# A change to a kernel

A Trainium2 kernel in raw Bass. Each change is traced through the code before it is run; then its result is given, and at the end why.

## The inputs

From the reference program:

~~~python
kernel_name = 'mk_sandwich_d1_jaxref_r4_c9ff54'
~~~

The reference program's inputs, by name, type and shape:

~~~text
L0_attn_x: float32 [8, 512, 256]
L0_attn_in_proj_w: float32 [512, 256]
L0_attn_conv_w: float32 [512, 4]
L0_attn_x_proj_w: float32 [33, 512]
L0_attn_dt_proj_w: float32 [512, 1]
L0_attn_dt_proj_b: float32 [512]
L0_attn_A_log: float32 [512, 16]
L0_attn_D: float32 [512]
L0_attn_out_proj_w: float32 [256, 512]
L0_attn_norm_w: float32 [256]
L0_attn_norm_b: float32 [256]
L0_ffn_gate_w: float32 [256, 8]
L0_ffn_sh_gate: float32 [256, 512]
L0_ffn_sh_up: float32 [256, 512]
L0_ffn_sh_down: float32 [512, 256]
L0_ffn_rt_gate: float32 [8, 256, 512]
L0_ffn_rt_up: float32 [8, 256, 512]
L0_ffn_rt_down: float32 [8, 512, 256]
~~~

## The kernel

This version passes the check below. Parts that the changes do not touch are left out, as marked.

~~~python
from contextlib import ExitStack
import numpy as np
import concourse.bass as bass
from concourse import mybir
from concourse.alu_op_type import AluOpType as ALU
F32 = mybir.dt.float32
BF16 = mybir.dt.bfloat16
I32 = mybir.dt.int32
U32 = mybir.dt.uint32
ACT = mybir.ActivationFunctionType
AX = mybir.AxisListType
P = 128
EPS = 1e-5
HALF_ROOT = float(np.sqrt(0.5))
LN_MARGIN = 2e-9
def build(nc, x, winT, conv_w, xprojT, dt_w, dt_b, A_log, D, woutT, norm_w, norm_b,
          gate_w, sh_gate, sh_up, sh_down, rt_gate, rt_up, rt_down, out):
    NB, L, DIM = x.shape
    DIN = winT.shape[1]
    N = A_log.shape[1]
    TAPS = conv_w.shape[1]
    KC = DIM // P
    C = DIN // P
    J = L // P
    NT = NB * J
    TOK = NB * L
    E, _, FF = rt_gate.shape
# ... lines 28 to 34 stand in the diff
    xn_d = nc.dram_tensor("xn_rows", (TOK, DIM), F32).ap()
    xnT_d = nc.dram_tensor("xn_columns", (NB, P, KC * L), F32).ap()
    xs_d = nc.dram_tensor("slot_in", (SLOT_TILES * P, DIM), F32).ap()
    y_d = nc.dram_tensor("slot_out", (SLOT_TILES * P, DIM), F32).ap()
    ctx = ExitStack()
    with ctx:
        def sb(name, shape, dt=F32, where=ctx):
            return where.enter_context(nc.sbuf_tensor(name, shape, dt))
        def sem(name):
            return ctx.enter_context(nc.semaphore(name))
# ... lines 45 to 50 stand in the diff
        mone = sb("mone", [P, 1])
        zrow = sb("zrow", [P, DIM])
        carrier = sb("carrier", [P, 1])
        A = ExitStack()
        ctx.enter_context(A)
        win = sb("win", [P, KC, DIN], where=A)
        cw = sb("cw", [P, C, TAPS], where=A)
        xp = sb("xp", [P, C, 1 + G3], where=A)
        w_dt = sb("w_dt", [P, C, P], where=A)
        w_bc = sb("w_bc", [P, C, 4, G3], where=A)
        dtw = sb("dtw", [P, C], where=A)
        dtb = sb("dtb", [P, C], where=A)
        alog = sb("alog", [P, C, N], where=A)
        aneg = sb("aneg", [P, C, N], where=A)
        dcol = sb("dcol", [P, C], where=A)
        wout = sb("wout", [P, C, DIM], where=A)
        nw = sb("nw", [P, KC], where=A)
        nb_ = sb("nb", [P, KC], where=A)
# ... lines 69 to 90 stand in the diff
        xnTb = sb("xnTb", [P, KC, L], where=A)
        bst = [sb(f"bst{i}", [P, J, 6], where=A) for i in range(4)]
        mv = [sb(f"mv{i}", [P, J, 2], where=A) for i in range(4)]
        lnv = [sb(f"lnv{i}", [P, J], where=A) for i in range(4)]
        rstd = [sb(f"rstd{i}", [P, J], where=A) for i in range(4)]
        nmr = [sb(f"nmr{i}", [P, J], where=A) for i in range(4)]
# ... lines 97 to 100 left out
        wg = sb("wg", [P, E, KC, FF], where=WG)
        WG.close()
        HALF = NT // 2
        fx1 = sb("fx1", [P, HALF, DIM], where=M)
        sb("wg_rest", [P, E * KC * FF - HALF * DIM], where=M)
        wu = sb("wu", [P, E, KC, FF], where=M)
        wd = sb("wd", [P, E, FC, DIM], where=M)
        SH = ExitStack()
        ctx.enter_context(SH)
        shg = sb("shg", [P, KC, FF], where=SH)
        shu = sb("shu", [P, KC, FF], where=SH)
        shd = sb("shd", [P, FC, DIM], where=SH)
        xg = [sb("xg0", [P, KC, L], where=SH)]
        SH.close()
        fx0 = sb("fx0", [P, HALF, DIM], where=M)
        ysh = sb("ysh", [P, NT, DIM], where=M)
        sg = [sb(f"sg{i}", [P, FF], where=M) for i in range(2)]
        xg.append(sb("xg1", [P, KC, L], where=M))
        xsl = [sb(f"xsl{i}", [P, DIM], where=M) for i in range(2)]
        xsT = [sb(f"xsT{i}", [P, KC, P], where=M) for i in range(2)]
        MS = ExitStack()
        ctx.enter_context(MS)
        actS = [sb(f"actS{i}", [P, FC, L], where=MS) for i in range(2)]
# ... lines 124 to 149 left out
        xrow = [sb(f"xrow{i}", [P, J, DIM], where=R) for i in range(2)]
# ... lines 151 to 159 left out
        aexp = sem("aexp")
        zeroed = sem("zeroed")
        x_loaded = sem("x_loaded")
# ... lines 163 to 169 stand in the diff
        weighted = sem("weighted")
        summed = sem("summed")
        vf = sem("vector_front_chain")
        vb = sem("vector_back_chain")
        sf = sem("scalar_chain")
# ... lines 175 to 183 left out
        xh_ready = sem("xh_ready")
        dtin_ready = sem("dtin_ready")
        proj_ready = sem("proj_ready")
        z_done = sem("z_done")
        sq_ready = sem("sq_ready")
        soft_ready = sem("soft_ready")
# ... lines 190 to 196 stand in the diff
        x1_normed = sem("x1_normed")
        x1_ready = sem("x1_ready")
        xn_ready = sem("xn_ready")
# ... lines 200 to 205 left out
        xnT_kept = sem("xnT_kept")
# ... lines 207 to 257 left out
        def _(sp):
# ... lines 259 to 274 left out
            sp.dma_start(xs_d.rearrange("(t p) c -> p t c", p=P),
                         zrow[:].unsqueeze(1).broadcast_to([P, SLOT_TILES, DIM])).then_inc(slots_zeroed, 16)
# ... lines 277 to 312 left out
            for b in range(2, NB):
                sp.wait_ge(scattered[b % 2], 16 * J * (b // 2))
# ... lines 315 to 321 left out
            def load_residual(dst, h):
                for g in range(NB // 2):
                    rows = slice((h * NB // 2 + g) * J, (h * NB // 2 + g + 1) * J)
                    sp.dma_start(dst[:, g * J:(g + 1) * J, :], x1t_v[:, rows, :]).then_inc(f_loaded[h], 16)
            sp.wait_ge(s_down, 2 * NB)
            load_residual(fx0, 0)
            with sp.Fori(0, SLOT_TILES - 4, 2) as s:
# ... lines 329 to 341 left out
            for h, src in enumerate((fx0, fx1)):
                with sp.Fori(h * NQ // 2, (h + 1) * NQ // 2 - 1, 2) as q:
# ... lines 344 to 348 left out
        def _(pool):
            nc.gpsimd.memset(zrow[:], 0.0).then_inc(zeroed, 1)
            nc.gpsimd.memset(ident[:], 0.0).then_inc(ident_made, 1)
# ... lines 352 to 384 stand in the diff
            pool.wait_ge(xn_stored, 16 * NB)
            nc.gpsimd.iota(iotaEi[:], pattern=[[1, E]], base=-E, channel_multiplier=0)
            nc.gpsimd.iota(iotaJi[:], pattern=[[1, SLOT_TILES]], base=0, channel_multiplier=0)
# ... lines 388 to 396 left out
            for b in range(NB):
                pool.wait_ge(xrow_loaded[b % 2], 16 * (b // 2 + 1))
                nc.gpsimd.tensor_tensor(xrow[b % 2][:], xrow[b % 2][:],
                                        score[:, b * J:(b + 1) * J].unsqueeze(2).broadcast_to([P, J, DIM]),
                                        ALU.mult).then_inc(xrow_scaled, 1)
                pool.wait_ge(xrow_scaled, b + 1)
                for j in range(J):
                    t = b * J + j
# ... lines 405 to 418 left out
        def _(act):
# ... lines 420 to 423 left out
            nc.scalar.activation(alog[:], alog[:], ACT.Exp).then_inc(aexp, 1)
            act.wait_ge(setup, 1)
            def inv_std(i, b):
                act.wait_ge(mv_ready[i], b + 1)
                nc.scalar.activation(lnv[i][:], mv[i][:, :, 1], ACT.Ln, bias=epsc[:]).then_inc(rs_ready[i], 1)
                act.wait_ge(rs_ready[i], 2 * b + 1)
                nc.scalar.activation(rstd[i][:], lnv[i][:], ACT.Exp, scale=-0.5).then_inc(rs_ready[i], 1)
            def normed(i, b, dst, src):
                act.wait_ge(mv_ready[i], b + 1)
                nc.scalar.activation(lnv[i][:], mv[i][:, :, 1], ACT.Ln, bias=epsc[:])
                nc.scalar.activation(nmr[i][:], mv[i][:, :, 0], ACT.Identity, scale=-1.0).then_inc(rs_ready[i], 1)
                act.wait_ge(rs_ready[i], 3 * b + 1)
                nc.scalar.activation(rstd[i][:], lnv[i][:], ACT.Exp, scale=-0.5).then_inc(rs_ready[i], 1)
                act.wait_ge(rs_ready[i], 3 * b + 2)
                for j in range(J):
                    last = nc.scalar.activation(nmr[i][:, j:j + 1], nmr[i][:, j:j + 1], ACT.Identity,
                                                scale=rstd[i][:, j:j + 1])
                last.then_inc(rs_ready[i], 1)
                act.wait_ge(rs_ready[i], 3 * b + 3)
                for j in range(J):
# ... lines 444 to 458 stand in the diff
                            act.wait_ge(inproj_ready, C * f)
# ... lines 460 to 480 stand in the diff
                        last = nc.scalar.activation(acc[:, c], psF[:], ACT.Identity,
                                                    scale=dtw[:, c:c + 1], bias=dtb[:, c:c + 1])
# ... lines 483 to 560 stand in the diff
                u = g * FC + c
                act.wait_ge(s_up, u + 1)
                if not (isinstance(u, int) and u < 2):
                    act.wait_ge(s_act, u - 1)
                nc.scalar.activation(sg[c % 2][:], psY[:, c % 2], ACT.Silu).then_inc(s_silu, 1)
            def sh_keep(g):
                for h in range(2):
                    act.wait_ge(s_down, 2 * g + h + 1)
                    nc.scalar.activation(ysh[:, bass.ds(g * J + 2 * h, 2), :].rearrange("p a c -> p (a c)"),
                                         (psF, psG)[h][:], ACT.Identity).then_inc(s_kept, 1)
# ... lines 571 to 581 left out
            with act.Fori(2, NB - 3, 2) as g:
# ... lines 583 to 592 left out
            def rt_silu(s, i):
# ... lines 594 to 596 left out
                nc.scalar.activation(sg[i][:], psY[:, i], ACT.Silu).then_inc(r_silu, 1)
            def rt_out(s, i):
# ... lines 599 to 601 left out
                nc.scalar.activation(yo[i][:], (psF, psG)[i][:, 0:DIM], ACT.Identity).then_inc(yo_ready, 1)
# ... lines 603 to 610 left out
            with act.Fori(2, SLOT_TILES - 2, 2) as s:
# ... lines 612 to 620 left out
            def fin(q, i):
                act.wait_ge(f_mv, q + 1)
                nc.scalar.activation(fln[i][:], fmv[i][:, :, 1], ACT.Ln, bias=epsc[:])
                nc.scalar.activation(fnm[i][:], fmv[i][:, :, 0], ACT.Identity, scale=-1.0).then_inc(f_rs, 1)
                act.wait_ge(f_rs, 3 * q + 1)
                nc.scalar.activation(frs[i][:], fln[i][:], ACT.Exp, scale=-0.5).then_inc(f_rs, 1)
                act.wait_ge(f_rs, 3 * q + 2)
                for h in range(2):
                    last = nc.scalar.activation(fnm[i][:, h:h + 1], fnm[i][:, h:h + 1], ACT.Identity,
                                                scale=frs[i][:, h:h + 1])
                last.then_inc(f_rs, 1)
                act.wait_ge(f_rs, 3 * q + 3)
                for h in range(2):
                    last = nc.scalar.activation(fy[i][:, h, :], fy[i][:, h, :], ACT.Identity,
                                                scale=frs[i][:, h:h + 1], bias=fnm[i][:, h:h + 1])
                last.then_inc(f_normed, 1)
            with act.Fori(0, NT // 2 - FRING + 1, FRING) as q:
                for i in range(FRING):
                    fin(q + i, i)
        VF_PER = 10
        VB_PER = 2
        @block.vector
# ... lines 643 to 649 stand in the diff
            for g in range(4):
                nc.vector.tensor_copy(w_bc[:, :, g, :], xp[:, :, 1:1 + G3])
            dve.wait_ge(ident_made, 2)
            nc.vector.tensor_tensor(sel_f[:], ident[:, 0:G3], ident[:, 64:64 + G3], ALU.add).then_inc(vf, 1)
            dve.wait_ge(vf, 1)
            nc.vector.tensor_tensor(sel[:], sel_f[:], ident[:, 96:96 + G3], ALU.add)
            dve.wait_ge(aexp, 1)
            nc.vector.tensor_scalar(aneg[:], alog[:], -1.0, None, ALU.mult).then_inc(setup, 1)
            VF0 = 1
            class Chain:
                def __init__(self, s, per, base):
                    self.s, self.per, self.base, self.n = s, per, base, 0
                def link(self, b, ins):
                    self.n += 1
                    ins.then_inc(self.s, 1)
                    dve.wait_ge(self.s, b * self.per + self.base + (self.n - 1) % self.per + 1)
            cf = Chain(vf, VF_PER, VF0)
            cb = Chain(vb, VB_PER, 0)
            def stats(i, chain, b, src):
                for j in range(J):
                    last = nc.vector.bn_stats(out=bst[i][:, j, :], in_=src[:, j, :])
                chain.link(b, last)
                nc.vector.memset(carrier[:], 0.0)
                for j in range(J):
                    last = nc.vector.bn_aggr(out=mv[i][:, j, :], in_=bst[i][:, j, :])
                last.then_inc(mv_ready[i], 1)
            def normed(i, b, dst, src):
                dve.wait_ge(rs_ready[i], 2 * (b + 1))
                dve.wait_ge(mv_ready[i], b + 1)
                for j in range(J):
                    last = nc.vector.tensor_scalar(dst[:, j, :], src[:, j, :], mv[i][:, j, 0:1],
                                                   rstd[i][:, j:j + 1], ALU.subtract, ALU.mult)
                return last
            def front(f, par, slot_):
                first = isinstance(f, int) and f == 0
                if slot_ == 1:
                    dve.wait_ge(x_loaded, 16 * (f + 1))
                    stats(0, cf, f, xin)
                if slot_ == 3:
# ... lines 689 to 696 stand in the diff
                            last = nc.vector.scalar_tensor_tensor(
                                out=acc[:, c, s:L], in0=sq[:, c, 0:L - s],
                                scalar=cw[:, c, TAPS - 1 - s:TAPS - s], in1=acc[:, c, s:L],
                                op0=ALU.mult, op1=ALU.add)
                            if s == TAPS - 1:
# ... lines 702 to 708 stand in the diff
                    cf.link(f, last)
                    nc.vector.tensor_copy(parts[par][64:P], rest[64:P]).then_inc(parts_ready, 1)
# ... lines 711 to 733 stand in the diff
                                                       (psF, psG)[h][:],
                                                       h0[par][:, 2 * h:2 * h + 2].rearrange("p a c -> p (a c)"),
                                                       ALU.add)
# ... lines 737 to 750 stand in the diff
            def beside(i, par, do_front, do_back, d):
                if do_back:
                    back(i - 1, 1 - par, d)
# ... lines 754 to 787 stand in the diff
                ins.then_inc(rc, 1)
                dve.wait_ge(rc, rn[0])
            def bt(a):
                return a.unsqueeze(2).broadcast_to([P, NT, E])
            def be(a):
                return a.unsqueeze(1).broadcast_to([P, NT, E])
# ... lines 794 to 797 left out
            link(nc.vector.tensor_copy(iotaE[:], iotaEi[:]))
            nc.vector.tensor_reduce(out=mx[:], in_=logits[:], axis=AX.X, op=ALU.max).then_inc(mx_ready, 1)
            dve.wait_ge(mx_ready, 1)
            link(nc.vector.tensor_tensor(q[:], logits[:], bt(mx[:]), ALU.is_equal))
            link(nc.vector.tensor_tensor(q[:], q[:], be(iotaE[:]), ALU.mult))
            link(nc.vector.tensor_reduce(out=mn[:], in_=q[:], axis=AX.X, op=ALU.min))
            nc.vector.tensor_tensor(oh[:], be(iotaE[:]), bt(mn[:]), ALU.is_equal).then_inc(oh_ready, 1)
            def sh_act(g, gp, c):
                u = g * FC + c
                dve.wait_ge(s_silu, u + 1)
                if c == 0 and not (isinstance(g, int) and g < 2):
                    dve.wait_ge(s_down, 2 * (g - 1))
                nc.vector.tensor_tensor(actS[gp][:, c], sg[c % 2][:], psY[:, 2 + c % 2], ALU.mult).then_inc(s_act, 1)
# ... lines 811 to 813 left out
            link(nc.vector.tensor_copy(cnt[:].rearrange("p t e -> p (t e)"), psC[:, 0:NT * E]))
            for e in range(E):
                last = nc.vector.tensor_tensor_scan(incl[:, :, e], onesT[:], cnt[:, :, e], 0.0, ALU.mult, ALU.add)
            link(last)
            link(nc.vector.tensor_tensor(q[:].rearrange("p t e -> p (t e)"), psB[:, 0:NT * E],
                                         incl[:].rearrange("p t e -> p (t e)"), ALU.add))
            link(nc.vector.tensor_tensor(q[:], q[:], cnt[:], ALU.subtract))
            link(nc.vector.tensor_scalar(ti[:], incl[:, NT - 1, :], float(P - 1), None, ALU.add))
# ... lines 822 to 840 left out
            def copy_xsT(s, i):
# ... lines 842 to 844 left out
                nc.vector.tensor_copy(xsT[i][:].rearrange("p k t -> p (k t)"), psB[:, 0:KC * P]).then_inc(xsT_copied, 1)
            def rt_act(s, i):
# ... lines 847 to 849 left out
                nc.vector.tensor_tensor(actN[i][:], sg[i][:], psY[:, 2 + i], ALU.mult).then_inc(r_act, 1)
            def copy_actT(s, i):
# ... lines 852 to 854 left out
                nc.vector.tensor_copy(actT[i][:].rearrange("p k t -> p (k t)"), psC[:]).then_inc(actT_copied, 1)
# ... lines 856 to 875 left out
            def fin_sum(q, i):
                dve.wait_ge(gathered[i], (32 // FRING) * (q - i) + 32)
                nc.vector.tensor_tensor(fy[i][:], fy[i][:], ysh[:, bass.ds(2 * q, 2), :], ALU.add).then_inc(f_chain, 1)
# ... lines 879 to 887 left out
            def fin_out(q, i, dst, first):
                dve.wait_ge(f_normed, q + 1)
                pair = dst[:, bass.ds(2 * (q - first), 2), :]
                nc.vector.tensor_tensor(pair, fy[i][:], pair, ALU.add).then_inc(f_ready, 1)
# ... lines 892 to 903 left out
        def _(pe):
# ... lines 905 to 907 left out
            def bcast_row(dst, par, r):
                return nc.tensor.matmul(dst[:], sel[:, r:r + 1].broadcast_to([P, P]), parts[par][:],
# ... lines 910 to 916 stand in the diff
                        pe.wait_ge(parts_ready, 2 * f)
                    if not (isinstance(f, int) and f < 2):
                        pe.wait_ge(ao_done, f - 1)
                    for k in range(KC):
                        for j in range(J):
# ... lines 922 to 959 stand in the diff
                    else:
                        pe.wait_ge(z_done, fronts + 1)
                        pe.wait_ge(parts_ready, 2 * (fronts + 1))
                    for k in range(KC):
                        for j in range(J):
# ... lines 965 to 1014 stand in the diff
                    pe.wait_ge(xg_loaded[i], 8 * (g - i) + 16)
                if not (isinstance(u, int) and u < 2):
                    pe.wait_ge(s_act, u - 1)
                for w, bank in ((shg, psY[:, c % 2]), (shu, psY[:, 2 + c % 2])):
                    for k in range(KC):
# ... lines 1020 to 1026 stand in the diff
            pe.wait_ge(oh_ready, 1)
            oh = rt["oh"][:].rearrange("p t e -> p (t e)")
            nc.tensor.matmul(psB[:, 0:NT * E], upper[:], oh, start=True, stop=True).then_inc(rank_ready, 1)
            nc.tensor.matmul(psC[:, 0:NT * E], ones[:], oh, start=True, stop=True).then_inc(rank_ready, 1)
            def sh_down_(g, gp):
                pe.wait_ge(s_act, (g + 1) * FC)
                for j in range(J):
                    if j % 2 == 0 and not (isinstance(g, int) and g == 0):
                        pe.wait_ge(s_kept, 2 * g + j // 2 - 1)
                    for c in range(FC):
                        last = nc.tensor.matmul((psF, psG)[j // 2][:, (j % 2) * DIM:(j % 2 + 1) * DIM],
# ... lines 1038 to 1044 left out
            with pe.Fori(2, NB - 1, 2) as g:
# ... lines 1046 to 1050 left out
            def xsT_(s, i):
                pe.wait_ge(xsl_loaded[i], 8 * (s - i) + 16)
                if not (isinstance(s, int) and s == 0):
                    pe.wait_ge(xsT_copied, s)
                for k in range(KC):
                    last = nc.tensor.transpose(psB[:, k * P:(k + 1) * P], xsl[i][:, k * P:(k + 1) * P], ident[:])
# ... lines 1057 to 1144 left out
~~~

## The check

Each version is built for the chip and then run in the instruction-level simulator with its race detector on. The run must end, and the outputs must be finite and agree with the reference within bounds. A version can fail by a data race, a semaphore race, a deadlock, NaN or inf, wrong values, a read of memory that it has not written, or a refusal by the build. The simulator fills memory that was never written with NaN and refuses most reads of bytes that still belong to an earlier tile.

## Change 1, to the kernel above

~~~diff
--- before.py
+++ after.py
@@ -28,7 +28,14 @@
     FC = FF // P
     SLOT_TILES = (TOK + E * (P - 1)) // P
     CL = C * L
-    RING = 4
+    H = 2
+    CH = C // H
+    Q = H * N
+    RD = 4
+    RS = 8
+    SUM_LAG = 3
+    AHEAD = 3
+    C_FROM = 21
     FRING = 8
     G3 = 2 * N
     x1_d = nc.dram_tensor("x1_rows", (TOK, DIM), F32).ap()
@@ -45,6 +52,7 @@
         ps = [ctx.enter_context(nc.psum_tensor(f"bank{i}", [P, 512], F32)) for i in range(4, 8)]
         psY = ctx.enter_context(nc.psum_tensor("psY", [P, C, L], F32))
         psB, psC, psF, psG = ps
+        psX = psY[:, CH:C]
         ident = sb("ident", [P, P])
         logits = sb("logits", [P, NT, E])
         epsc = sb("epsc", [P, 1])
@@ -69,22 +77,23 @@
         gw = sb("gw", [P, KC, E], where=A)
         sel_f = sb("sel_f", [P, G3], where=A)
         sel = sb("sel", [P, G3], BF16, where=A)
-        decay = [sb(f"decay{i}", [P, C, L], where=A) for i in range(RING)]
-        st = [sb(f"state{i}", [P, C, L], where=A) for i in range(RING)]
+        decay = [sb(f"decay{i}", [P, CH, L], where=A) for i in range(RD)]
+        st = [sb(f"state{i}", [P, CH, L], where=A) for i in range(RS)]
         dt = [sb(f"dt{i}", [P, C, L], where=A) for i in range(2)]
         xh = [sb(f"xh{i}", [P, C, L], where=A) for i in range(2)]
         acc = sb("acc", [P, C, L], where=A)
         tmp = sb("tmp", [P, C, L], where=A)
+        sq = sb("sq", [P, C, L], where=A)
         yv = sb("yv", [P, C, L], where=A)
-        sq = sb("sq", [P, C, L], where=A)
-        bbc = [sb(f"bbc{i}", [P, L], where=A) for i in range(RING)]
+        cbc = sb("cbc", [P, N, L], where=A)
         parts = [sb(f"parts{i}", [P, L], BF16, where=A) for i in range(2)]
         rest = sb("rest", [P, L], where=A)
         xin = sb("xin", [P, J, DIM], where=A)
         xres = sb("xres", [P, J, DIM], where=A)
         h0 = [sb(f"h0_{i}", [P, J, DIM], where=A) for i in range(2)]
-        h1 = sb("h1", [P, J, DIM], where=A)
-        hT = sb("hT", [P, KC, L], where=A)
+        lt = sb("lt", [P, C, L], where=A)
+        h1 = lt[:, 0:C // 2].rearrange("p c (j d) -> p (c j) d", d=DIM)
+        hT = lt[:, C // 2:C]
         ao = sb("ao", [P, J, DIM], where=A)
         x1 = sb("x1", [P, J, DIM], where=A)
         xn = sb("xn", [P, J, DIM], where=A)
@@ -163,7 +172,7 @@
         xres_loaded = sem("xres_loaded")
         b_bcast = sem("b_bcast")
         c_bcast = sem("c_bcast")
-        b_copied = sem("b_copied")
+        c_copied = sem("c_copied")
         decay_ready = sem("decay_ready")
         bx_ready = sem("bx_ready")
         scanned = sem("scanned")
@@ -190,7 +199,7 @@
         loss_ready = sem("loss_ready")
         parts_ready = sem("parts_ready")
         dt_ready = sem("dt_ready")
-        yv_done = sem("yv_done")
+        y_kept = sem("y_kept")
         ys_ready = sem("ys_ready")
         oproj_ready = sem("oproj_ready")
         ao_done = sem("ao_done")
@@ -352,33 +361,29 @@
             pool.wait_ge(ident_made, 1)
             nc.gpsimd.affine_select(out=ident[:], in_=ident[:], compare_op=ALU.not_equal, fill=1.0, base=0,
                                     pattern=[[-1, P]], channel_multiplier=1).then_inc(ident_made, 1)
-            def input_step(b, par, d):
-                n = b * N + d
-                if d == 0:
-                    pool.wait_ge(xh_ready, b + 1)
-                pool.wait_ge(b_copied, n + 1)
-                if not (isinstance(n, int) and n < RING):
-                    pool.wait_ge(summed, n - RING + 1)
-                nc.gpsimd.tensor_tensor(st[d % RING][:], xh[par][:],
-                                        bbc[d % RING][:].unsqueeze(1).broadcast_to([P, C, L]),
-                                        ALU.mult).then_inc(bx_ready, 1)
+            def weigh(i, q):
+                h, n = divmod(q, N)
+                k = i * Q + q
+                if h == 0:
+                    pool.wait_ge(c_copied, i * N + n + 1)
+                pool.wait_ge(scanned, k + 1)
+                w = st[q % RS]
+                nc.gpsimd.tensor_tensor(w[:], w[:], cbc[:, n].unsqueeze(1).broadcast_to([P, CH, L]),
+                                        ALU.mult).then_inc(weighted, 1)
             def loss(f, par):
                 pool.wait_ge(soft_ready, f + 1)
-                nc.gpsimd.tensor_tensor(yv[:], yv[:], dt[par][:], ALU.subtract).then_inc(loss_ready, 1)
-            def front_loss(i, par, d):
-                if d == N - 2:
-                    loss(i + 1, 1 - par)
+                nc.gpsimd.tensor_tensor(lt[:], lt[:], dt[par][:], ALU.subtract).then_inc(loss_ready, 1)
+            def iteration(i, par, do_front):
+                for q in range(Q):
+                    weigh(i, q)
+                    if do_front and q == 24:
+                        loss(i + 1, 1 - par)
             loss(0, 0)
-            for d in range(N):
-                input_step(0, 0, d)
-                front_loss(0, 0, d)
-            with pool.Fori(1, NB - 2, 2) as b:
-                for q in range(2):
-                    for d in range(N):
-                        input_step(b + q, (1 + q) % 2, d)
-                        front_loss(b + q, (1 + q) % 2, d)
-            for d in range(N):
-                input_step(NB - 1, 1, d)
+            iteration(0, 0, True)
+            with pool.Fori(1, NB - 2, 2) as i:
+                iteration(i, 1, True)
+                iteration(i + 1, 0, True)
+            iteration(NB - 1, 1, False)
             pool.wait_ge(xnT_kept, 16 * NB)
             pool.wait_ge(logit_kept, NB)
             pool.wait_ge(x1_stored, 16 * NB)
@@ -444,15 +449,16 @@
                     last = nc.scalar.activation(dst[:, j, :], src[:, j, :], ACT.Identity,
                                                 scale=rstd[i][:, j:j + 1], bias=nmr[i][:, j:j + 1])
                 return last
-            def front(f, par, slot_):
+            def front(f, par, q):
                 first = isinstance(f, int) and f == 0
-                if slot_ == 2:
+                if q == 2:
                     inv_std(0, f)
-                if slot_ == 4:
+                if q == 6:
                     if not first:
                         act.wait_ge(h1T_ready, KC * f)
+                        act.wait_ge(dt_ready, f)
                     normed(1, f, h1, h0[par]).then_inc(h1_ready, 1)
-                if slot_ == 5:
+                if q == 10:
                     for k in range(KC):
                         act.wait_ge(h1T_ready, KC * f + k + 1)
                         if k == 0 and not first:
@@ -460,21 +466,21 @@
                         last = nc.scalar.activation(hT[:, k], (psF, psG)[k][:], ACT.Identity,
                                                     scale=nw[:, k:k + 1], bias=nb_[:, k:k + 1])
                     last.then_inc(hT_ready, 1)
-                if slot_ in (6, 7):
-                    for c in (0, 1) if slot_ == 6 else (2, 3):
+                if q in (12, 14):
+                    for c in (0, 1) if q == 12 else (2, 3):
                         act.wait_ge(inproj_ready, C * f + c + 1)
                         if c == 0 and not first:
                             act.wait_ge(dt_ready, f)
                         nc.scalar.activation(acc[:, c], (psF, psG)[c % 2][:], ACT.Identity,
                                              scale=cw[:, c, TAPS - 1:TAPS])
                         nc.scalar.activation(sq[:, c], (psF, psG)[c % 2][:], ACT.Identity).then_inc(tap_done, 1)
-                if slot_ == 9:
+                if q == 17:
                     act.wait_ge(conv_done, C * (f + 1))
                     if not (isinstance(f, int) and f < 2):
-                        act.wait_ge(yv_done, f - 1)
+                        act.wait_ge(y_kept, H * (f - 1))
                     nc.scalar.activation(xh[par][:], acc[:], ACT.Silu).then_inc(xh_ready, 1)
                     ln_exp_tables()
-                if slot_ == 10:
+                if q == 20:
                     act.wait_ge(dtin_ready, f + 1)
                     act.wait_ge(xh_ready, f + 1)
                     for c in range(C):
@@ -483,78 +489,86 @@
                     last.then_inc(z_done, 1)
                     act.wait_ge(z_done, f + 1)
                     nc.scalar.activation(tmp[:], acc[:], ACT.Abs).then_inc(sf, 1)
-                if slot_ == 11:
+                if q == 21:
                     act.wait_ge(sf, 4 * f + 1)
                     nc.scalar.activation(tmp[:], tmp[:], ACT.Exp, scale=-1.0).then_inc(sf, 1)
-                if slot_ == 12:
+                if q == 22:
                     act.wait_ge(sf, 4 * f + 2)
-                    if not (isinstance(f, int) and f < 2):
-                        act.wait_ge(oproj_ready, 2 * f - 2)
-                    nc.scalar.activation(yv[:], tmp[:], ACT.Identity, bias=1.0).then_inc(sf, 1)
+                    nc.scalar.activation(lt[:], tmp[:], ACT.Identity, bias=1.0).then_inc(sf, 1)
                     act.wait_ge(sf, 4 * f + 3)
-                    nc.scalar.activation(yv[:], yv[:], ACT.Identity, bias=mone[:]).then_inc(sf, 1)
+                    nc.scalar.activation(lt[:], lt[:], ACT.Identity, bias=mone[:]).then_inc(sf, 1)
+                if q == 23:
                     act.wait_ge(sf, 4 * f + 4)
-                    nc.scalar.activation(dt[par][:], yv[:], ACT.Ln, bias=1.0).then_inc(soft_ready, 1)
+                    nc.scalar.activation(dt[par][:], lt[:], ACT.Ln, bias=1.0).then_inc(soft_ready, 1)
                     nc.scalar.activation(sq[:], tmp[:], ACT.Square, scale=HALF_ROOT).then_inc(sq_ready, 1)
-            def back(b, slot_):
-                if slot_ == 1:
-                    act.wait_ge(yv_done, b + 1)
+            def back(b, q):
+                if q == 4:
+                    act.wait_ge(y_kept, H * (b + 1))
                     nc.scalar.activation(yv[:], yv[:], ACT.Silu).then_inc(ys_ready, 1)
                     ln_exp_tables()
-                if slot_ == 8:
+                if q == 10:
                     act.wait_ge(xres_loaded, 16 * (b + 1))
                     normed(2, b, x1, ao).then_inc(x1_normed, 1)
-                if slot_ == 13:
+                if q == 15:
                     normed(3, b, xn, x1).then_inc(xn_ready, 1)
-                if slot_ == 14:
+                if q == 23:
                     for k in range(KC):
                         act.wait_ge(xnT_ready, KC * b + k + 1)
                         last = nc.scalar.activation(xnTb[:, k], (psF, psG)[k][:], ACT.Identity)
                     last.then_inc(xnT_copied, 1)
-            def copy_b(n, r):
-                act.wait_ge(b_bcast, n + 1)
-                if not (isinstance(n, int) and n < RING):
-                    act.wait_ge(bx_ready, n - RING + 1)
-                nc.scalar.activation(bbc[r][:], psB[:], ACT.Identity).then_inc(b_copied, 1)
-            def decays(n, par, d):
-                if not (isinstance(n, int) and n < RING):
-                    act.wait_ge(scanned, n - RING + 1)
-                for c in range(C):
-                    e = nc.scalar.activation(decay[d % RING][:, c, 1:L], dt[par][:, c, 1:L], ACT.Exp,
-                                             scale=aneg[:, c, d:d + 1])
+            def keep_c(b, n):
+                act.wait_ge(c_bcast, b * N + n + 1)
+                if not (isinstance(b, int) and b == 0):
+                    act.wait_ge(weighted, (b - 1) * Q + N + n + 1)
+                nc.scalar.activation(cbc[:, n], psC[:], ACT.Identity).then_inc(c_copied, 1)
+            def decays(k, par, q):
+                h, n = divmod(q, N)
+                if not (isinstance(k, int) and k < RD):
+                    act.wait_ge(scanned, k - RD + 1)
+                for c in range(CH):
+                    e = nc.scalar.activation(decay[q % RD][:, c, 1:L], dt[par][:, h * CH + c, 1:L], ACT.Exp,
+                                             scale=aneg[:, h * CH + c, n:n + 1])
                 e.then_inc(decay_ready, 1)
             def iteration(i, par, do_front, do_back, last):
-                for d in range(N):
-                    n = i * N + d
-                    if d == N - 1 and not last:
-                        act.wait_ge(dt_ready, i + 2)
-                    if not (last and d == N - 1):
-                        decays(n + 1, par if d < N - 1 else 1 - par, (d + 1) % N)
-                    if not (last and d >= N - 2):
-                        copy_b(n + 2, (d + 2) % RING)
+                for q in range(Q):
+                    ahead = q + AHEAD
+                    if ahead < Q:
+                        decays(i * Q + ahead, par, ahead)
+                    elif not last:
+                        if ahead == Q:
+                            act.wait_ge(dt_ready, i + 2)
+                        decays(i * Q + ahead, 1 - par, ahead - Q)
+                    if not do_back:
+                        if q + 2 < N:
+                            keep_c(i, q + 2)
+                    elif q + Q - C_FROM - 1 < N:
+                        keep_c(i, q + Q - C_FROM - 1)
+                    if do_front and q > C_FROM:
+                        keep_c(i + 1, q - C_FROM - 1)
                     if do_back:
-                        back(i - 1, d)
+                        back(i - 1, q)
                     if do_front:
-                        front(i + 1, 1 - par, d)
-            for s in range(N):
-                front(0, 0, s)
-            copy_b(0, 0)
-            copy_b(1, 1)
+                        front(i + 1, 1 - par, q)
+            for q in range(Q):
+                front(0, 0, q)
+            keep_c(0, 0)
+            keep_c(0, 1)
             act.wait_ge(dt_ready, 1)
-            decays(0, 0, 0)
+            for q in range(AHEAD):
+                decays(q, 0, q)
             iteration(0, 0, True, False, False)
             with act.Fori(1, NB - 2, 2) as i:
                 iteration(i, 1, True, True, False)
                 iteration(i + 1, 0, True, True, False)
             iteration(NB - 1, 1, False, True, True)
-            for s in range(2):
-                back(NB - 1, s)
+            for q in range(10):
+                back(NB - 1, q)
             for dst, src in ((shg, sh_gate), (shu, sh_up), (shd, sh_down)):
                 act.dma_start(dst[:], src.rearrange("(k p) n -> p k n", p=P)).then_inc(sh_loaded, 16)
             act.wait_ge(xnT_kept, 16 * (NB - 1))
             act.dma_start(xg[0][:].rearrange("p k t -> p (k t)"), xnT_d[0]).then_inc(xg_loaded[0], 16)
-            for s in range(2, N):
-                back(NB - 1, s)
+            for q in range(10, Q):
+                back(NB - 1, q)
             act.wait_ge(mx_ready, 1)
             nc.scalar.activation(score[:], mx[:], ACT.Sigmoid).then_inc(score_ready, 1)
             def sh_silu(g, c):
@@ -643,7 +657,7 @@
         def _(dve):
             nc.vector.memset(epsc[:], EPS)
             nc.vector.memset(mone[:], -1.0)
-            for i in range(RING):
+            for i in range(RD):
                 nc.vector.memset(decay[i][:], 0.0)
             dve.wait_ge(consts, 16 * NCONST)
             nc.vector.tensor_copy(w_dt[:], xp[:, :, 0:1].broadcast_to([P, C, P]))
@@ -689,8 +703,8 @@
                     normed(0, f, h0[par], xin).then_inc(h0_ready, 1)
                     dve.wait_ge(h0_ready, f + 1)
                     stats(1, cf, f, h0[par])
-                if slot_ in (7, 8):
-                    pair = (0, 1) if slot_ == 7 else (2, 3)
+                if slot_ in (13, 15):
+                    pair = (0, 1) if slot_ == 13 else (2, 3)
                     dve.wait_ge(tap_done, C * f + pair[1] + 1)
                     for s in range(1, TAPS):
                         for c in pair:
@@ -702,7 +716,7 @@
                                 last.then_inc(conv_done, 1)
                         if s < TAPS - 1:
                             cf.link(f, last)
-                if slot_ == 12:
+                if slot_ == 19:
                     dve.wait_ge(proj_ready, f + 1)
                     cf.link(f, nc.vector.tensor_copy(parts[par][:], psG[:]))
                     last = nc.vector.tensor_tensor(rest[64:P], psG[64:P, :], parts[par][64:P], ALU.subtract)
@@ -711,23 +725,25 @@
                     dve.wait_ge(parts_ready, 2 * f + 1)
                     nc.vector.tensor_tensor(parts[par][96:P], rest[96:P], parts[par][96:P],
                                             ALU.subtract).then_inc(parts_ready, 1)
-                if slot_ == 14:
+                if slot_ == 26:
                     dve.wait_ge(loss_ready, f + 1)
                     dve.wait_ge(sq_ready, f + 1)
-                    cf.link(f, nc.vector.scalar_tensor_tensor(out=yv[:], in0=yv[:], scalar=LN_MARGIN, in1=sq[:],
+                    cf.link(f, nc.vector.scalar_tensor_tensor(out=lt[:], in0=lt[:], scalar=LN_MARGIN, in1=sq[:],
                                                               op0=ALU.add, op1=ALU.min))
-                    cf.link(f, nc.vector.tensor_tensor(tmp[:], tmp[:], yv[:], ALU.subtract))
+                    cf.link(f, nc.vector.tensor_tensor(tmp[:], tmp[:], lt[:], ALU.subtract))
                     nc.vector.scalar_tensor_tensor(out=dt[par][:], in0=acc[:], scalar=0.0, in1=tmp[:],
                                                    op0=ALU.max, op1=ALU.add).then_inc(dt_ready, 1)
+            def keep_y(b, h, par):
+                dve.wait_ge(summed, b * Q + (h + 1) * N)
+                if h == 0 and not (isinstance(b, int) and b == 0):
+                    dve.wait_ge(oproj_ready, 2 * b)
+                for c in range(CH):
+                    last = nc.vector.scalar_tensor_tensor(out=yv[:, h * CH + c], in0=xh[par][:, h * CH + c],
+                                                          scalar=dcol[:, h * CH + c:h * CH + c + 1], in1=psY[:, c],
+                                                          op0=ALU.mult, op1=ALU.add)
+                last.then_inc(y_kept, 1)
             def back(b, par, slot_):
-                if slot_ == 0:
-                    dve.wait_ge(summed, N * (b + 1))
-                    for c in range(C):
-                        last = nc.vector.scalar_tensor_tensor(out=yv[:, c], in0=xh[par][:, c],
-                                                              scalar=dcol[:, c:c + 1], in1=psY[:, c],
-                                                              op0=ALU.mult, op1=ALU.add)
-                    last.then_inc(yv_done, 1)
-                if slot_ == 3:
+                if slot_ == 8:
                     for h in range(2):
                         dve.wait_ge(oproj_ready, 2 * b + h + 1)
                         last = nc.vector.tensor_tensor(ao[:, 2 * h:2 * h + 2].rearrange("p a c -> p (a c)"),
@@ -737,14 +753,14 @@
                     last.then_inc(ao_done, 1)
                     dve.wait_ge(ao_done, b + 1)
                     stats(2, cb, b, ao)
-                if slot_ == 9:
+                if slot_ == 11:
                     dve.wait_ge(xres_loaded, 16 * (b + 1))
                     dve.wait_ge(x1_normed, b + 1)
                     nc.vector.tensor_tensor(x1[:], x1[:], xres[:], ALU.add).then_inc(x1_ready, 1)
-                if slot_ == 10:
+                if slot_ == 12:
                     dve.wait_ge(x1_ready, b + 1)
                     stats(3, cb, b, x1)
-                if slot_ == 15:
+                if slot_ == 26:
                     dve.wait_ge(logit_ready, b + 1)
                     nc.vector.tensor_copy(logits[:, bass.ds(b * J, J), :].rearrange("p j e -> p (j e)"),
                                           psF[:, 0:J * E]).then_inc(logit_kept, 1)
@@ -754,34 +770,41 @@
                 if do_front:
                     front(i + 1, 1 - par, d)
             def iteration(i, par, do_front, do_back):
-                for d in range(N):
-                    n = i * N + d
-                    dve.wait_ge(decay_ready, n + 1)
-                    dve.wait_ge(bx_ready, n + 1)
-                    w = st[d % RING]
-                    nc.vector.tensor_tensor_scan(w[:].rearrange("p c t -> p (c t)"),
-                                                 decay[d % RING][:].rearrange("p c t -> p (c t)"),
-                                                 w[:].rearrange("p c t -> p (c t)"),
+                for q in range(Q):
+                    h, n = divmod(q, N)
+                    k = i * Q + q
+                    if q == 0:
+                        dve.wait_ge(xh_ready, i + 1)
+                    dve.wait_ge(b_bcast, k + 1)
+                    if not (isinstance(k, int) and k == 0):
+                        dve.wait_ge(scanned, k)
+                    nc.vector.tensor_tensor(psX, xh[par][:, h * CH:(h + 1) * CH],
+                                            psB[:].unsqueeze(1).broadcast_to([P, CH, L]),
+                                            ALU.mult).then_inc(bx_ready, 1)
+                    dve.wait_ge(decay_ready, k + 1)
+                    if not (isinstance(k, int) and k < RS):
+                        dve.wait_ge(summed, k - RS + 1)
+                    dve.wait_ge(bx_ready, k + 1)
+                    nc.vector.tensor_tensor_scan(st[q % RS][:].rearrange("p c t -> p (c t)"),
+                                                 decay[q % RD][:].rearrange("p c t -> p (c t)"),
+                                                 psX.rearrange("p c t -> p (c t)"),
                                                  0.0, ALU.mult, ALU.add).then_inc(scanned, 1)
-                    late = d in (0, 3)
-                    if not late:
-                        beside(i, par, do_front, do_back, d)
-                    dve.wait_ge(c_bcast, n + 1)
-                    dve.wait_ge(scanned, n + 1)
-                    nc.vector.tensor_tensor(w[:], w[:],
-                                            psC[:].unsqueeze(1).broadcast_to([P, C, L]),
-                                            ALU.mult).then_inc(weighted, 1)
-                    if late:
-                        beside(i, par, do_front, do_back, d)
-            for s in range(N):
-                front(0, 0, s)
+                    if n == SUM_LAG - 1:
+                        if h == 1:
+                            keep_y(i, 0, par)
+                        elif do_back:
+                            keep_y(i - 1, 1, 1 - par)
+                    beside(i, par, do_front, do_back, q)
+            for q in range(Q):
+                front(0, 0, q)
             iteration(0, 0, True, False)
             with dve.Fori(1, NB - 2, 2) as i:
                 iteration(i, 1, True, True)
                 iteration(i + 1, 0, True, True)
             iteration(NB - 1, 1, False, True)
-            for s in range(N):
-                back(NB - 1, 1, s)
+            keep_y(NB - 1, 1, 1)
+            for q in range(Q):
+                back(NB - 1, 1, q)
             rn = [0]
             def link(ins):
                 rn[0] += 1
@@ -910,7 +933,7 @@
                                         start=True, stop=True)
             def front(f, par, slot_):
                 first = isinstance(f, int) and f == 0
-                if slot_ == 4:
+                if slot_ == 9:
                     pe.wait_ge(h1_ready, f + 1)
                     if not first:
                         pe.wait_ge(z_done, f)
@@ -922,38 +945,38 @@
                             last = nc.tensor.transpose((psF, psG)[k][:, j * P:(j + 1) * P],
                                                        h1[:, j, k * P:(k + 1) * P], ident[:])
                         last.then_inc(h1T_ready, 1)
-                if slot_ in (5, 6):
+                if slot_ in (11, 13):
                     pe.wait_ge(hT_ready, f + 1)
-                    for c in (0, 1) if slot_ == 5 else (2, 3):
+                    for c in (0, 1) if slot_ == 11 else (2, 3):
                         if c >= 2:
                             pe.wait_ge(tap_done, C * f + c - 1)
                         for k in range(KC):
                             last = nc.tensor.matmul((psF, psG)[c % 2][:], win[:, k, c * P:(c + 1) * P], hT[:, k],
                                                     start=(k == 0), stop=(k == KC - 1))
                         last.then_inc(inproj_ready, 1)
-                if slot_ == 9:
+                if slot_ == 18:
                     pe.wait_ge(xh_ready, f + 1)
-                    for c in range(C):
-                        last = nc.tensor.matmul(psF[:], w_dt[:, c], xh[par][:, c], start=(c == 0), stop=(c == C - 1))
-                    last.then_inc(dtin_ready, 1)
-                if slot_ == 10:
                     for c in range(C):
                         last = nc.tensor.matmul(psG[:], w_bc[:, c].rearrange("p g r -> p (g r)"), xh[par][:, c],
                                                 start=(c == 0), stop=(c == C - 1))
                     last.then_inc(proj_ready, 1)
+                if slot_ == 19:
+                    for c in range(C):
+                        last = nc.tensor.matmul(psF[:], w_dt[:, c], xh[par][:, c], start=(c == 0), stop=(c == C - 1))
+                    last.then_inc(dtin_ready, 1)
             def back(b, slot_, fronts):
-                if slot_ in (1, 2):
+                if slot_ in (5, 6):
                     pe.wait_ge(ys_ready, b + 1)
                     pe.wait_ge(z_done, fronts)
                     pe.wait_ge(parts_ready, 2 * fronts)
-                    h = slot_ - 1
+                    h = slot_ - 5
                     for j in (2 * h, 2 * h + 1):
                         for c in range(C):
                             last = nc.tensor.matmul((psF, psG)[h][:, (j % 2) * DIM:(j % 2 + 1) * DIM],
                                                     yv[:, c, j * P:(j + 1) * P], wout[:, c],
                                                     start=(c == 0), stop=(c == C - 1))
                     last.then_inc(oproj_ready, 1)
-                if slot_ == 13:
+                if slot_ == 22:
                     pe.wait_ge(xn_ready, b + 1)
                     if isinstance(fronts, int) and fronts == NB:
                         pe.wait_ge(ao_done, b + 1)
@@ -965,50 +988,68 @@
                             last = nc.tensor.transpose((psF, psG)[k][:, j * P:(j + 1) * P],
                                                        xn[:, j, k * P:(k + 1) * P], ident[:])
                         last.then_inc(xnT_ready, 1)
-                if slot_ == 14:
+                if slot_ == 25:
                     pe.wait_ge(xnT_copied, b + 1)
                     for j in range(J):
                         for k in range(KC):
                             last = nc.tensor.matmul(psF[:, j * E:(j + 1) * E], xnTb[:, k, j * P:(j + 1) * P],
                                                     gw[:, k], start=(k == 0), stop=(k == KC - 1))
                     last.then_inc(logit_ready, 1)
-                if slot_ == 15:
+                if slot_ == 28:
                     pe.wait_ge(logit_kept, b + 1)
+            def spread_c(b, par, n):
+                if n == 0:
+                    pe.wait_ge(parts_ready, 2 * (b + 1))
+                if not (isinstance(b, int) and b == 0 and n == 0):
+                    pe.wait_ge(c_copied, b * N + n)
+                bcast_row(psC, par, N + n).then_inc(c_bcast, 1)
+            def total(i, q):
+                h, n = divmod(q, N)
+                k = i * Q + q
+                pe.wait_ge(weighted, k + 1)
+                if n == 0 and not (isinstance(k, int) and k == 0):
+                    pe.wait_ge(y_kept, H * i + h)
+                for c in range(CH):
+                    s = nc.tensor.matmul(psY[:, c], ident[:], st[q % RS][:, c], start=(n == 0), stop=(n == N - 1))
+                s.then_inc(summed, 1)
             def iteration(i, par, do_front, do_back, last):
-                for d in range(N):
-                    n = i * N + d
-                    pe.wait_ge(weighted, n + 1)
-                    if not (last and d == N - 1):
-                        bcast_row(psC, par if d < N - 1 else 1 - par, N + (d + 1) % N).then_inc(c_bcast, 1)
-                    if not (last and d >= N - 3):
-                        if d == N - 3:
+                for q in range(Q):
+                    k = i * Q + q
+                    if not (last and q == Q - 1):
+                        pe.wait_ge(bx_ready, k + 1)
+                        if q == Q - 1:
                             pe.wait_ge(parts_ready, 2 * (i + 2))
-                        pe.wait_ge(b_copied, n + 3)
-                        bcast_row(psB, par if d < N - 3 else 1 - par, (d + 3) % N).then_inc(b_bcast, 1)
+                        bcast_row(psB, par if q < Q - 1 else 1 - par, (q + 1) % N).then_inc(b_bcast, 1)
+                    if not do_back:
+                        if q + 2 < N:
+                            spread_c(i, par, q + 2)
+                    elif q + Q - C_FROM < N:
+                        spread_c(i, par, q + Q - C_FROM)
+                    if do_front and q >= C_FROM:
+                        spread_c(i + 1, 1 - par, q - C_FROM)
                     if do_back:
-                        back(i - 1, d, i + 1)
+                        back(i - 1, q, i + 1)
                     if do_front:
-                        front(i + 1, 1 - par, d)
-                    if d == 0 and do_back:
-                        pe.wait_ge(yv_done, i)
-                    for c in range(C):
-                        s = nc.tensor.matmul(psY[:, c], ident[:], st[d % RING][:, c], start=(d == 0), stop=(d == N - 1))
-                    s.then_inc(summed, 1)
-            for s in range(N):
-                front(0, 0, s)
+                        front(i + 1, 1 - par, q)
+                    if q >= SUM_LAG:
+                        total(i, q - SUM_LAG)
+                    elif do_back:
+                        total(i - 1, Q + q - SUM_LAG)
+            for q in range(Q):
+                front(0, 0, q)
             pe.wait_ge(parts_ready, 2)
-            bcast_row(psC, 0, N).then_inc(c_bcast, 1)
-            for r in range(3):
-                if r > 0:
-                    pe.wait_ge(b_copied, r)
-                bcast_row(psB, 0, r).then_inc(b_bcast, 1)
+            bcast_row(psB, 0, 0).then_inc(b_bcast, 1)
+            spread_c(0, 0, 0)
+            spread_c(0, 0, 1)
             iteration(0, 0, True, False, False)
             with pe.Fori(1, NB - 2, 2) as i:
                 iteration(i, 1, True, True, False)
                 iteration(i + 1, 0, True, True, False)
             iteration(NB - 1, 1, False, True, True)
-            for s in range(N):
-                back(NB - 1, s, NB)
+            for q in range(Q - SUM_LAG, Q):
+                total(NB - 1, q)
+            for q in range(Q):
+                back(NB - 1, q, NB)
             def sh_up_(g, c, i):
                 u = g * FC + c
                 if c == 0:
@@ -1020,7 +1061,7 @@
                         last = nc.tensor.matmul(bank, w[:, k, c * P:(c + 1) * P], xg[i][:, k],
                                                 start=(k == 0), stop=(k == KC - 1))
                 last.then_inc(s_up, 1)
-            pe.wait_ge(yv_done, NB)
+            pe.wait_ge(y_kept, H * NB)
             pe.wait_ge(sh_loaded, 48)
             sh_up_(0, 0, 0)
             sh_up_(0, 1, 0)
~~~

### Trace

1. The diff in order.
 - Constants: `RING` goes; `H=2, CH, Q=H*N, RD=4, RS=8, SUM_LAG=3, AHEAD=3, C_FROM=21` arrive.
 - PSUM: `psX = psY[:, CH:C]`.
 - SBUF: half-size `decay` (4) and `st` (8); `sq` moved before `yv`; `bbc` becomes `cbc`; `lt` replaces `h1` and `hT`, which become views of it.
 - Semaphores: `b_copied` to `c_copied`, `yv_done` to `y_kept`.
 - Pool: `weigh` multiplies `st` by `cbc`; loss runs on `lt`.
 - Scalar: new slots, `keep_c`, half-channel `decays` three ahead.
 - Vector: B product into `psX`, scan from `psX`, `keep_y` per half.
 - Tensor: B row per step, `spread_c`, `total` lagging by 3.

2. Shapes. `w_bc` is four groups of `G3`, read as 128 columns, so G3=32, N=16, Q=32. A bank is 512 fp32, so L=512; C=4, CH=2, J=4, KC=2, DIM=256. `psY` is four banks and `psX` the last two of them. `h1` is lt[:,0:2], which merges to [P,4,256]; `hT` is [P,2,512]. Both fit their uses.

3. Operands. The product reads `xh` (SBUF) and `psB` (PSUM) and writes fp32 `psX`. The scan reads `decay` (SBUF) and `psX`. `keep_y` reads `xh` and one `psY` bank. The Trainium skill allows VectorE one tensor input from PSUM; each has exactly one. Pool's `weigh` touches only `st` and `cbc`, both SBUF.

4. Space, fp32 words per partition, taking NT=32 and E=8. Outside A: 128+256+1+1+256+1=643. A's weights through `sel`: about 3428. Then decay 4096, st 8192, dt 4096, xh 4096, acc/tmp/sq/yv 8192, cbc 8192, parts 512, rest 512, xin 1024, xres 1024, h0 2048, lt 2048, ao/x1/xn/xnTb 4096, statistics 176. The sum is 52375 words, 209500 bytes, against about 208 KiB. About 3.3 KB remain for padding; NT*E=512 would cost 1 KiB more. It fits.

5. Does the early load of `shg` hit live A data? If M starts where A does, wg, wu and wd take 24576 words, the three shared weights 24576-27648 and xg0 27648-28672. In A, acc is about 23908-25956, tmp to 28004, sq to 30052, yv to 32100. The loads cover acc, tmp and part of sq, dead after the last front; the scalar queue passed `dt_ready` for it. `yv`, still read by the output projection, lies above. That explains the swap of `sq` and `yv`. The sync engine's own load waits are left out.

6. `psB` and `psX` reuse. PE waits `bx_ready, k+1` before writing row k+1, so row k has been read. DVE waits `scanned, k` before rewriting psX and `bx_ready, k+1` before scanning. At k=0 there is no earlier reader. For k=32, PE at q=31 waits `parts_ready, 2*(i+2)` and uses `1-par`. Closed.

7. Rings. Scan k into st[q%8] waits `summed, k-7`, meaning total k-8 is done; Q is a multiple of 8, so slots line up across iterations. Decay k waits `scanned, k-3`, meaning scan k-4 is done. Column 0 is zeroed in all four slots, which resets the flattened scan per channel. Pool waits `scanned, k+1` before multiplying in place; PE waits `weighted, k+1`.

8. C rows. Iteration 0: prologue n=0,1, then n=q+2 up to 15. Later: n=0..10 at PE q=21..31, then n=q+11 at q=0..4 gives 11..15. ACT keeps n=0..9 at q=22..31 and 10..15 at q=0..5. `spread_c` waits `c_copied, b*N+n`, so psC has been emptied. Could `keep_c` overwrite a row still needed? It waits `weighted, (b-1)*Q+N+n+1`, the second-half use of that row. Pool's first half waits `c_copied, i*N+n+1`. Every row appears once.

9. `psY` halves. `total(i,0)` waits y_kept 2i; `total(i,16)` waits 2i+1. DVE at q=18 runs `keep_y(i,0)`, waiting summed 32i+16, which is total 15 at PE q=18. At q=2 `keep_y(i-1,1)` waits 32i, total(i-1,31) at PE q=2. Could this hang? PE q=18 needs bx 19, which DVE issues before `keep_y`, and `xh_ready` from ACT q=17. That needs scan 16, DVE's convolution at 15 and y_kept 2i from q=2. All are behind DVE's stop, so it proceeds.

10. `yv` and `xh`. `keep_y(b,0)` waits `oproj_ready, 2*b`, both projections of b-1, themselves after SiLU. SiLU waits `y_kept, H*(b+1)`. xh[1-par] is rewritten after y_kept 2(f-1), after the last product and skip read of f-2.

11. `lt` aliasing. h1 at ACT q=6 waits `dt_ready, f`, after DVE's last read of the previous lt. hT at q=10 follows on the same queue. At q=22 lt overwrites both: h1's transposes ended through `h1T_ready`, hT's matmuls through `inproj_ready` up to 4f+4 at q=14. Pool waits `soft_ready`, DVE waits `loss_ready`, and PE never sees lt after that. Closed.

12. Deadlock around q=22-29. PE 22 first sends its B row, then waits for C row 0 kept by ACT at 22, which needs scan 21 and weigh 16: available. PE then waits z_done (ACT 20) and xn_ready (ACT 15). ACT 23 keeps C row 1 before waiting for PE 22's transposes. Pool's loss after weigh 24 needs ACT 23; DVE 26 needs it and PE 25's logits, which need ACT 23's copy. PE 25's C row 4 needs ACT 25 after scan 24. ACT 29 waits dt_ready from DVE 26. No edge goes back.

13. psF and psG. PE 9 follows ao_done for f>=2. PE 18 writes psG and 19 psF, after xh_ready, so after the taps read both. PE 22 waits z_done and parts_ready; 28 waits logit_kept before the next 5. The order inside a front now has proj before dtin, matching DVE 19 and ACT 20. Vector chain links per front stay 1+1+4+2+2=10 with TAPS=4.

14. Ends. Startup: B row 0, C rows 0 and 1, decays 0..2, then decay 3 needs no wait. The tail runs totals 29..31, `keep_y(NB-1,1,1)`, then the back slots. Shared matmuls wait `y_kept, H*NB`, after the last psX scan in DVE order. Channel indices `h*CH+c` agree in decays, product, `dcol` and yv, so the arithmetic is the former sum in two halves.

15. No fault is found in printed lines. The riskiest new accesses are the sharing of `lt`, closed by `act.wait_ge(dt_ready, f)` and `inproj_ready`, and the single psX, closed by `dve.wait_ge(scanned, k)`. What remains is A's 8 KiB growth shifting the overlay, where some sync waits are unprinted. The forecast is a pass.

Verdict before the run: it passes the check (chance of passing: 77 in 100).

### Result

The version passed the check.

## Why change 1 passed

A near version failed with a data race:

~~~text
RaceCondition: Single-core race (core 0)
WRITE(xg0) without proper synchronization with prior op WRITE(yv) which is Activation instruction #1089, but this WRITE is only synchronized with Activation instructions through #1088. The current op is SDMA packets on HWDGE queue of Activation (qActDynamicHW) engines 0,1,2,3,4,5,6,7,8,9,10,11,12,13,14,15 (#3 on engine 0).
Prior Instruction I-2312 : ACT Activation wait:S[y_kept]>=16 out=[dt.float32@yv_set:[[2048, 128], [1, 2048]]] in=[dt.float32@yv_set:[[2048, 128], [1, 2048]], 0, 1, 0] func=ActivationFunctionType.Silu  update:S[ys_ready]++1
[cut]
~~~

From that version to this one:

~~~diff
--- before.py
+++ after.py
@@ -84,6 +84,6 @@
         acc = sb("acc", [P, C, L], where=A)
         tmp = sb("tmp", [P, C, L], where=A)
+        sq = sb("sq", [P, C, L], where=A)
         yv = sb("yv", [P, C, L], where=A)
-        sq = sb("sq", [P, C, L], where=A)
         cbc = sb("cbc", [P, N, L], where=A)
         parts = [sb(f"parts{i}", [P, L], BF16, where=A) for i in range(2)]
~~~

The easiest place to break was the overlay of the shared-expert loads on block A. The scalar queue issues those DMAs after `for q in range(10): back(NB - 1, q)`, which includes the SiLU rewriting `yv`, and waits only `xnT_kept` before the `xg0` load. Nothing there waits for that SiLU to complete or for the output projection that reads `yv`.

The near version declared `yv` right after `tmp`. Its message names the pair: the `xg0` write is ordered through Activation #1088, while the `yv` write is #1089. With E=8, `xg0` covers words 27648-28672 of A, and the buffer after `tmp` starts at about 28004.

Declaring `sq` there moves `yv` to about 30052, clear of the load. `sq` is dead: its last use feeds `dt_ready`, and the scalar queue passed `dt_ready` NB at `act.wait_ge(dt_ready, i + 2)`.

The first kernel also had `yv` before `sq`, but its full-size `decay` ring put `yv` 4096 words higher, at about 32100. Halving `decay` brought it under the load.

The rule is from the code and message: a DMA into overlaid bytes needs a wait or an explicit drain covering their last use by a compute instruction. The Trainium skill agrees that the sequencer waits only for earlier instructions to be dispatched, not to complete. The pass settles nothing about the chip.

The trace in hindsight. The forecast was right. Step 5 decided it: it placed `xg0` over `tmp` and part of `sq`, left `yv` above, and gave the reason for the swap. Its base was a guess; the near message fits it, and `y_kept>=16` with H=2 confirms NB=8, so NT=32.

Step 15 is false in "A's 8 KiB growth shifting the overlay": the net growth is 8 KiB, but `acc` and `tmp`, under the loads, moved down 16 KiB because `decay` lost 4096 words; `cbc` lies above `yv`. It also ranked `lt` and `psX` above the overlay. Step 11 is false in "PE never sees lt after that": PE reads `h1` and `hT`, views of `lt`, in the next front.

The pass closes the doubt about space and, in the simulator, the overlay.

To carry over. When a change resizes or reorders buffers in a scope that later loads overlay, recompute which buffer lies under each early DMA, and check that a wait or an explicit drain on the issuing queue covers that buffer's last use.
